# A change to a kernel

A Trainium2 kernel in raw Bass. Each change is traced through the code before it is run; then its result is given, and at the end why.

## The inputs

From the reference program:

~~~python
kernel_name = 'mk_flamingo_gated_d1_seqx_r8_361fb1'
~~~

The reference program's inputs, by name, type and shape:

~~~text
x: float32 [8, 128, 512]
ctx_4096: float32 [8, 128, 512]
mask_BxSxS2_bk0: bool [8, 128, 128]
g_xattn: float32 [1]
g_ffn: float32 [1]
L0_xattn_position_bias: float32 [32, 128, 128]
L0_xattn_ln_weight: float32 [512]
L0_xattn_w_q: float32 [4096, 512]
L0_xattn_w_k: float32 [4096, 512]
L0_xattn_w_v: float32 [4096, 512]
L0_xattn_w_out: float32 [512, 4096]
L0_ffn_W_base: float32 [512, 512]
L0_ffn_b_base: float32 [512]
L0_ffn_W_router: float32 [8, 512]
L0_ffn_A: float32 [8, 16, 512]
L0_ffn_B: float32 [8, 512, 16]
~~~

## The kernel

This version passes the check below. Parts that the changes do not touch are left out, as marked.

~~~python
from contextlib import ExitStack
import concourse.bass as bass
from concourse import mybir
F32 = mybir.dt.float32
F32R = mybir.dt.float32r
U8 = mybir.dt.uint8
U32 = mybir.dt.uint32
ALU = mybir.AluOpType
ACT = mybir.ActivationFunctionType
AX = mybir.AxisListType
P = 128
B = 8
D = 512
DC = D // P
H = 32
HALF = B // 2
W = HALF * P
PAIRS = H // 2
STEPS = 4 * PAIRS
E = 8
R = 16
ER = E * R
EPS = 1e-5
SCALING = 32 / R
MASKED = 1e30
def flamingo_block(nc, x, ctx_t, mask, gates, bias, ln_w, w_qk, w_v, w_o, w_base, w_lora, w_up, b_base, out):
    stack = ExitStack()
    with stack:
        def sb(name, shape, dt=F32):
            return stack.enter_context(nc.sbuf_tensor(name, shape, dt))
        def sem(name):
            return stack.enter_context(nc.semaphore(name))
# ... lines 33 to 38 left out
        v_hi = sb("v_hi", [P, B, 2 * P], F32R)
        v_lo = sb("v_lo", [P, B, 2 * P], F32R)
        at_hi = sb("at_hi", [P, 4, W], F32R)
        at_lo = sb("at_lo", [P, 4, W], F32R)
# ... lines 43 to 47 left out
        wv_hi = sb("wv_hi", [P, DC, 2 * P], F32R)
        wv_lo = sb("wv_lo", [P, DC, 2 * P], F32R)
        wo_hi = sb("wo_hi", [P, 2, D], F32R)
        wo_lo = sb("wo_lo", [P, 2, D], F32R)
        q_hi = sb("q_hi", [P, W], F32R)
        q_lo = sb("q_lo", [P, W], F32R)
        k_hi = sb("k_hi", [P, W], F32R)
        k_lo = sb("k_lo", [P, W], F32R)
        sc = sb("sc", [P, W])
        pr = sb("pr", [P, W])
        pt_hi = sb("pt_hi", [P, W], F32R)
        pt_lo = sb("pt_lo", [P, W], F32R)
        bias_sb = sb("bias_sb", [P, 2, P])
        bm = sb("bm", [P, HALF, P])
        mask8 = sb("mask8", [P, B, P], U8)
        mneg = sb("mneg", [P, B, P])
        allowed = sb("allowed", [P, B])
        ident = sb("ident", [P, P])
# ... lines 66 to 81 left out
        top = sb("top", [P, HALF, 8])
        top_i = sb("top_i", [P, HALF, 8], U32)
        top_f = sb("top_f", [P, HALF, 2])
        tw = sb("tw", [P, HALF, 2])
        hot = sb("hot", [P, 2, HALF, E])
        comb = sb("comb", [P, HALF, E])
        bb = sb("bb", [P, D])
        ps_q, ps_k, ps_s, ps_t, ps_v, ps_a, ps_o0, ps_o1 = [
            stack.enter_context(nc.psum_tensor(f"ps_{n}", [P, W], F32))
            for n in ("q", "k", "s", "t", "v", "a", "o0", "o1")]
        ps_o = [ps_o0, ps_o1]
        ps_x = [[ps_s, ps_t, ps_o0, ps_o1],
                [ps_a, ps_t, ps_o0, ps_o1]]
        ps_x1 = [ps_t, ps_q, ps_s, ps_v, ps_t, ps_o1, ps_t, ps_o1]
        ps_lora = [ps_k, ps_q]
        ps_base = [ps_s, ps_v, ps_a, ps_o0]
        x_in = [sem("x_in0"), sem("x_in1")]
        ctx_in = [sem("ctx_in0"), sem("ctx_in1")]
        mask_in, small_in, bb_in = sem("mask_in"), sem("small_in"), sem("bb_in")
        wqk_in = [sem("wqk_in0"), sem("wqk_in1")]
        wv_in, wo_in, bias_in = sem("wv_in"), sem("wo_in"), sem("bias_in")
        lora_in, base_in, up_in = sem("lora_in"), sem("base_in"), sem("up_in")
# ... lines 104 to 107 left out
        xr_used, xt_hi_ok, xt_lo_ok = sem("xr_used"), sem("xt_hi_ok"), sem("xt_lo_ok")
        ct_hi_ok, ct_lo_ok = sem("ct_hi_ok"), sem("ct_lo_ok")
        wqk_hi_ok = [sem("wqk_hi_ok0"), sem("wqk_hi_ok1")]
        wqk_lo_ok = [sem("wqk_lo_ok0"), sem("wqk_lo_ok1")]
        wv_hi_ok, wv_lo_ok, wo_hi_ok, wo_lo_ok = sem("wv_hi_ok"), sem("wv_lo_ok"), sem("wo_hi_ok"), sem("wo_lo_ok")
        q_ps, k_ps, s_ps, t_ps, v_ps, a_ps, o_ps = [sem(n) for n in ("q_ps", "k_ps", "s_ps", "t_ps", "v_ps", "a_ps", "o_ps")]
        q_hi_ok, q_lo_ok, k_hi_ok, k_lo_ok = [sem(n) for n in ("q_hi_ok", "q_lo_ok", "k_hi_ok", "k_lo_ok")]
        pt_hi_ok, pt_lo_ok, v_hi_ok, v_lo_ok = [sem(n) for n in ("pt_hi_ok", "pt_lo_ok", "v_hi_ok", "v_lo_ok")]
        at_hi_ok, at_lo_ok = sem("at_hi_ok"), sem("at_lo_ok")
        bm_ok, biased, nmax_ok, exp_ok, inv_ok, pr_ok, acc_ok = [
            sem(n) for n in ("bm_ok", "biased", "nmax_ok", "exp_ok", "inv_ok", "pr_ok", "acc_ok")]
        bn1_ok, mv1_ok, rstd1_ok, x1n_ok = [sem(n) for n in ("bn1_ok", "mv1_ok", "rstd1_ok", "x1n_ok")]
        x1t_ps, x1t_hi_ok, x1t_lo_ok = sem("x1t_ps"), sem("x1t_hi_ok"), sem("x1t_lo_ok")
        bg_ok, x1b_ok = sem("bg_ok"), sem("x1b_ok")
        ffn_hi_ok, ffn_lo_ok = sem("ffn_hi_ok"), sem("ffn_lo_ok")
        lora_ps, base_ps, route, lexp_ok, hw_ok = [sem(n) for n in ("lora_ps", "base_ps", "route", "lexp_ok", "hw_ok")]
        hwt_ps, hwt_hi_ok, hwt_lo_ok, y_ps, y_ok = [sem(n) for n in ("hwt_ps", "hwt_hi_ok", "hwt_lo_ok", "y_ps", "y_ok")]
        ctx_raw = res[:, :, :].rearrange("p b d -> p (b d)").rearrange("p (h c n) -> p h c n", h=2, c=DC)
        xr_buf = [sc[:, :], pr[:, :], raw_o[:, 0:D], raw_o[:, D:2 * D]]
        base_hi = wqk_hi[:, :, :].rearrange("p h n -> p (h n)").rearrange("p (c n) -> p c n", c=DC)
        base_lo = wqk_lo[:, :, :].rearrange("p h n -> p (h n)").rearrange("p (c n) -> p c n", c=DC)
        LW = ER + E
        lora_hi = wv_hi[:, :, :].rearrange("p c n -> p (c n)")[:, 0:DC * LW].rearrange("p (c n) -> p c n", c=DC)
        lora_lo = wv_lo[:, :, :].rearrange("p c n -> p (c n)")[:, 0:DC * LW].rearrange("p (c n) -> p c n", c=DC)
        up_hi, up_lo = q_hi, q_lo
        hw = bm
        ROUTE_SHIFTED = 4
        ROUTE_STEPS = 24
        def wqk(w, hp, which, c):
            at = (which * DC + c) * P
            return w[:, hp, at:at + P]
        def three_passes(pe, dst, pairs, first=True, last=True):
            n, total = 0, 3 * len(pairs)
            for (l_hi, l_lo), (r_hi, r_lo) in pairs:
                for a, b in ((l_hi, r_hi), (l_hi, r_lo), (l_lo, r_hi)):
                    mm = pe.matmul(dst, a, b, start=first and n == 0, stop=last and n == total - 1)
                    n += 1
            return mm
        def batches(i):
            return (2 * i, 2 * i + 1)
        block = stack.enter_context(nc.Block())
        @block.sync
        def _(sp):
            sp.dma_start(acc[:, 0:HALF, :], x[:, 0:HALF, :]).then_inc(x_in[0], 16)
            sp.dma_start(raw_v[:, :], w_v[0, :, :]).then_inc(wv_in, 16)
            sp.dma_start(acc[:, HALF:B, :], x[:, HALF:B, :]).then_inc(x_in[1], 16)
            sp.dma_start(raw_qk[:, 0, :], w_qk[0, :, :]).then_inc(wqk_in[0], 16)
            sp.dma_start(raw_qk[:, 1, :], w_qk[1, :, :]).then_inc(wqk_in[1], 16)
            sp.dma_start(mask8[:, :, :], mask).then_inc(mask_in, 16)
            sp.dma_start(bias_sb[:, :, :], bias[0, :, :, :]).then_inc(bias_in, 16)
            sp.dma_start(bb[:, :], b_base).then_inc(bb_in, 16)
            sp.wait_ge(xr_used, B)
            sp.dma_start(raw_o[:, :], w_o[0, :, :]).then_inc(wo_in, 16)
            with sp.Fori(0, PAIRS - 1) as i:
                sp.wait_ge(wv_lo_ok, i + 1)
                sp.dma_start(raw_v[:, :], w_v[i + 1, :, :]).then_inc(wv_in, 16)
                for hp in range(2):
                    sp.wait_ge(wqk_lo_ok[hp], i + 1)
                    sp.dma_start(raw_qk[:, hp, :], w_qk[2 * i + (2 + hp), :, :]).then_inc(wqk_in[hp], 16)
                sp.wait_ge(wo_lo_ok, i + 1)
                sp.dma_start(raw_o[:, :], w_o[i + 1, :, :]).then_inc(wo_in, 16)
                sp.wait_ge(bm_ok, 4 * i + 4)
                sp.dma_start(bias_sb[:, :, :], bias[i + 1, :, :, :]).then_inc(bias_in, 16)
            sp.wait_ge(wv_lo_ok, PAIRS)
            sp.dma_start(raw_v[:, 0:DC * LW], w_lora).then_inc(lora_in, 16)
            sp.wait_ge(wqk_lo_ok[0], PAIRS)
            sp.wait_ge(wqk_lo_ok[1], PAIRS)
            sp.dma_start(raw_qk[:, :, :].rearrange("p h n -> p (h n)"), w_base).then_inc(base_in, 16)
            sp.wait_ge(wo_lo_ok, PAIRS)
            sp.dma_start(raw_o[:, 0:D], w_up).then_inc(up_in, 16)
            for t in range(B):
                sp.wait_ge(y_ok, t + 1)
                sp.dma_start(out[:, t, :], res[:, t, :]).then_inc(stored, 16)
            sp.wait_ge(stored, 16 * B)
        @block.gpsimd
        def _(pool):
            pool.memset(ident[:, :], 0.0).then_inc(ident_zero, 1)
            pool.wait_ge(ident_zero, 1)
            pool.affine_select(out=ident[:, :], in_=ident[:, :], compare_op=ALU.not_equal, fill=1.0,
                               base=0, pattern=[[-1, P]], channel_multiplier=1).then_inc(ident_ok, 1)
            for e in range(E):
                pool.memset(expert[:, e:e + 1], float(e)).then_inc(consts_ok, 1)
            pool.memset(half_pow[:, :, :], -0.5).then_inc(consts_ok, 1)
            pool.wait_ge(consts_ok, E + 1)
            steps = [0]
            def link(op):
                op.then_inc(pool_chain, 1)
                steps[0] += 1
                pool.wait_ge(pool_chain, steps[0])
            for h in range(2):
                own = slice(HALF * h, HALF * h + HALF)
                pool.wait_ge(mv_ok, HALF * h + HALF)
                mean, var = mv[:, own, 0], mv[:, own, 1]
                link(pool.tensor_scalar(scales[:, 0, own], var, EPS, 0.0, ALU.add, ALU.add))
                link(pool.tensor_scalar(scales[:, 1, own], scales[:, 0, own], EPS, 0.0, ALU.mult, ALU.add))
                link(pool.tensor_tensor(scales[:, 1, own], scales[:, 1, own], var, ALU.add))
                link(pool.tensor_tensor(scales[:, :, own], scales[:, :, own], half_pow[:, :, :], ALU.pow))
                link(pool.tensor_tensor(shift[:, own], mean, scales[:, 1, own], ALU.mult))
                pool.tensor_scalar(shift[:, own], shift[:, own], -1.0, 0.0, ALU.mult, ALU.add).then_inc(scales_ok, 1)
            pool.wait_ge(mask_in, 16)
            pool.tensor_scalar(mneg[:, :, :], mask8[:, :, :], -1.0, MASKED, ALU.add, ALU.mult).then_inc(mneg_ok, 1)
            pool.wait_ge(mneg_ok, 1)
            def mask_step(s, j, g):
                if j == 0:
                    pool.wait_ge(bias_in, 16 * g + 16)
                own = slice(HALF * (j // 2), HALF * (j // 2) + HALF)
                head_bias = bias_sb[:, j % 2:j % 2 + 1, :].to_broadcast([P, HALF, P])
                pool.tensor_tensor(bm[:, :, :], head_bias, mneg[:, own, :], ALU.add).then_inc(bm_ok, 1)
            mask_step(0, 0, 0)
            pool.wait_ge(biased, 1)
            mask_step(1, 1, 0)
            with pool.Fori(0, PAIRS - 1) as i:
                for n, (j, g) in enumerate(((2, i), (3, i), (0, i + 1), (1, i + 1))):
                    s = 4 * i + (2 + n)
                    pool.wait_ge(biased, s)
                    mask_step(s, j, g)
            for s in range(STEPS - 2, STEPS):
                pool.wait_ge(biased, s)
                mask_step(s, s % 4, PAIRS - 1)
            for h in range(2):
                own = slice(HALF * h, HALF * h + HALF)
                pool.wait_ge(mv1_ok, HALF * h + HALF)
                link(pool.tensor_scalar(scales[:, 0, own], mv[:, own, 1], EPS, 0.0, ALU.add, ALU.add))
                pool.tensor_tensor(scales[:, 0, own], scales[:, 0, own], half_pow[:, 0, :], ALU.pow).then_inc(rstd1_ok, 1)
                if h == 0:
                    pool.wait_ge(bg_ok, 1)
                pool.wait_ge(x1n_ok, HALF * h + HALF)
                for t in range(HALF * h, HALF * h + HALF):
                    pool.tensor_tensor(acc[:, t, :], acc[:, t, :], bb[:, :], ALU.add).then_inc(x1b_ok, 1)
        @block.scalar
        def _(act):
# ... lines 239 to 242 left out
            def ctx_part(h):
                act.wait_ge(ctx_in[h], 16)
                act.activation(ct_hi[:, :, W * h:W * h + W], ctx_raw[:, h, :, :], ACT.Copy).then_inc(ct_hi_ok, 1)
            def split_wqk(hp, g):
                act.wait_ge(wqk_in[hp], 16 * g + 16)
                act.activation(wqk_hi[:, hp, :], raw_qk[:, hp, :], ACT.Copy).then_inc(wqk_hi_ok[hp], 1)
            def split_wv(g):
                act.wait_ge(wv_in, 16 * g + 16)
                act.activation(wv_hi[:, :, :], raw_v[:, :], ACT.Copy).then_inc(wv_hi_ok, 1)
            def split_wo(g):
                act.wait_ge(wo_in, 16 * g + 16)
                act.activation(wo_hi[:, :, :], raw_o[:, :], ACT.Copy).then_inc(wo_hi_ok, 1)
            def split_q(s):
                act.wait_ge(q_ps, s + 1)
                act.activation(q_hi[:, :], ps_q[:, :], ACT.Copy).then_inc(q_hi_ok, 1)
            def split_k(s):
                act.wait_ge(k_ps, s + 1)
                act.activation(k_hi[:, :], ps_k[:, :], ACT.Copy).then_inc(k_hi_ok, 1)
            def split_v(u, i):
                act.wait_ge(v_ps, u + 1)
                act.activation(v_hi[:, 2 * i:2 * i + 2, :], ps_v[:, :], ACT.Copy).then_inc(v_hi_ok, 1)
            def scale_tokens(h):
                act.wait_ge(scales_ok, h + 1)
                for t in range(HALF * h, HALF * h + HALF):
                    if h == 1:
                        act.wait_ge(xr_used, t - HALF + 1)
                    act.activation(xr_buf[t % HALF], acc[:, t, :], ACT.Identity, bias=shift[:, t:t + 1],
                                   scale=scales[:, 1, t:t + 1]).then_inc(xr_ok, 1)
            def token_hi(h):
                act.wait_ge(xr_used, HALF * h + HALF)
                for c in range(DC):
                    act.activation(xt_hi[:, c, W * h:W * h + W], ps_x[h][c][:, :], ACT.Copy,
                                   scale=lnw[:, c:c + 1]).then_inc(xt_hi_ok, 1)
# ... lines 276 to 290 left out
            def slot(s, j, g, qk=True, v=True):
                if j == 2 and v:
                    act.wait_ge(v_ps, s + 2)
                    split_wv(g + 1)
                act.wait_ge(nmax_ok, s + 1)
                for k in range(HALF):
                    own = slice(P * k, P * k + P)
                    last = act.activation(pr[:, own], sc[:, own], ACT.Exp, bias=nmax[:, k:k + 1], accum_out=sums[:, k:k + 1])
                last.then_inc(exp_ok, 1)
                if qk:
                    split_q(s + 1)
                if j == 2:
                    split_wo(g)
                if qk:
                    split_k(s + 1)
                act.wait_ge(t_ps, s + 1)
                act.activation(pt_hi[:, :], ps_t[:, :], ACT.Copy).then_inc(pt_hi_ok, 1)
                if j >= 2 and v:
                    split_wqk(j - 2, g + 1)
                if v:
                    split_v(s + 2, (j + 2) % 4)
                act.wait_ge(a_ps, s + 1)
                act.activation(at_hi[:, j, :], ps_a[:, :], ACT.Copy).then_inc(at_hi_ok, 1)
            slot(0, 0, 0)
            slot(1, 1, 0)
            with act.Fori(0, PAIRS - 1) as i:
                slot(4 * i + 2, 2, i)
                slot(4 * i + 3, 3, i)
                slot(4 * i + 4, 0, i + 1)
                slot(4 * i + 5, 1, i + 1)
            act.wait_ge(lora_in, 16)
            act.activation(lora_hi, raw_v[:, 0:DC * LW], ACT.Copy).then_inc(ffn_hi_ok, 1)
            slot(STEPS - 2, 2, PAIRS - 1, v=False)
            act.wait_ge(base_in, 16)
            act.activation(base_hi, raw_qk[:, :, :].rearrange("p h n -> p (h n)"), ACT.Copy).then_inc(ffn_hi_ok, 1)
            slot(STEPS - 1, 3, PAIRS - 1, qk=False, v=False)
            act.wait_ge(up_in, 16)
            act.activation(up_hi[:, :], raw_o[:, 0:D], ACT.Copy).then_inc(ffn_hi_ok, 1)
            def x1_hi(h):
                for t in range(HALF * h, HALF * h + HALF):
                    act.wait_ge(x1t_ps, t + 1)
                    act.activation(xt_hi[:, :, P * t:P * t + P], ps_x1[t][:, :], ACT.Copy).then_inc(x1t_hi_ok, 1)
            def router_exp(h):
                act.wait_ge(route, ROUTE_STEPS * h + ROUTE_SHIFTED)
                act.activation(lg[:, :, :], lg[:, :, :], ACT.Exp).then_inc(lexp_ok, 1)
            def hwt_hi(h):
                act.wait_ge(hwt_ps, h + 1)
                act.activation(pt_hi[:, :], ps_t[:, :], ACT.Copy).then_inc(hwt_hi_ok, 1)
            x1_hi(0)
            router_exp(0)
            x1_hi(1)
            hwt_hi(0)
            router_exp(1)
            hwt_hi(1)
        @block.vector
        def _(ve):
            def lo(dst, src, hi):
                return ve.tensor_tensor(dst, src, hi.bitcast(F32), ALU.subtract)
            def moments(batch_range, bn_sem, mv_sem):
                for t in batch_range:
                    ve.bn_stats(stats[:, t, :], acc[:, t, :]).then_inc(bn_sem, 1)
                for t in batch_range:
                    ve.wait_ge(bn_sem, t + 1)
                    ve.bn_aggr(mv[:, t, :], stats[:, t, :]).then_inc(mv_sem, 1)
            def start_sum(h):
                ve.wait_ge(tanh_ok, 1)
                ve.wait_ge(xr_ok, HALF * h + HALF)
                for t in range(HALF * h, HALF * h + HALF):
                    ve.tensor_scalar(res[:, t, :], acc[:, t, :], mv[:, t, 0:1], scales[:, 0, t:t + 1],
                                     ALU.subtract, ALU.mult).then_inc(ln_ok, 1)
                for t in range(HALF * h, HALF * h + HALF):
                    ve.wait_ge(ln_ok, t + 1)
                    ve.scalar_tensor_tensor(acc[:, t, :], res[:, t, :], tg[:, 0:1], acc[:, t, :],
                                            ALU.mult, ALU.add).then_inc(acc_ok, 1)
            def ctx_part(h):
                ve.wait_ge(ct_hi_ok, h + 1)
                lo(ct_lo[:, :, W * h:W * h + W], ctx_raw[:, h, :, :], ct_hi[:, :, W * h:W * h + W]).then_inc(ct_lo_ok, 1)
            def split_wqk(hp, g):
                ve.wait_ge(wqk_hi_ok[hp], g + 1)
                lo(wqk_lo[:, hp, :], raw_qk[:, hp, :], wqk_hi[:, hp, :]).then_inc(wqk_lo_ok[hp], 1)
            def split_wv(g):
                ve.wait_ge(wv_hi_ok, g + 1)
                lo(wv_lo[:, :, :], raw_v[:, :].rearrange("p (c n) -> p c n", c=DC), wv_hi[:, :, :]).then_inc(wv_lo_ok, 1)
            def split_wo(g):
                ve.wait_ge(wo_hi_ok, g + 1)
                lo(wo_lo[:, :, :], raw_o[:, :].rearrange("p (c n) -> p c n", c=2), wo_hi[:, :, :]).then_inc(wo_lo_ok, 1)
            def split_q(s):
                ve.wait_ge(q_hi_ok, s + 1)
                lo(q_lo[:, :], ps_q[:, :], q_hi[:, :]).then_inc(q_lo_ok, 1)
            def split_k(s):
                ve.wait_ge(k_hi_ok, s + 1)
                lo(k_lo[:, :], ps_k[:, :], k_hi[:, :]).then_inc(k_lo_ok, 1)
            def split_v(u, i):
                ve.wait_ge(v_hi_ok, u + 1)
                own = slice(2 * i, 2 * i + 2)
                lo(v_lo[:, own, :], ps_v[:, :].rearrange("p (b n) -> p b n", b=2), v_hi[:, own, :]).then_inc(v_lo_ok, 1)
            def token_lo(h):
                for c in range(DC):
                    ve.wait_ge(xt_hi_ok, DC * h + c + 1)
                    own = slice(W * h, W * h + W)
                    ve.scalar_tensor_tensor(xt_lo[:, c, own], ps_x[h][c][:, :], lnw[:, c:c + 1],
                                            xt_hi[:, c, own].bitcast(F32), ALU.mult, ALU.subtract).then_inc(xt_lo_ok, 1)
            def accumulate(w, i):
                for n, t in enumerate(batches(i)):
                    ve.wait_ge(o_ps, 2 * w + (n + 1))
                    ve.scalar_tensor_tensor(acc[:, t, :], ps_o[n][:, :], tg[:, 0:1], acc[:, t, :],
                                            ALU.mult, ALU.add).then_inc(acc_ok, 1)
# ... lines 398 to 413 left out
            ve.tensor_reduce(allowed[:, :], mask8[:, :, :], AX.X, ALU.max).then_inc(allowed_ok, 1)
            token_lo(1)
            ve.wait_ge(allowed_ok, 1)
            def slot(s, j, g, qk=True, v=True, o=True, while_exp=None, while_pt=None, after_pt=None):
                ve.wait_ge(s_ps, s + 1)
                ve.wait_ge(bm_ok, s + 1)
                ve.tensor_tensor(sc[:, :], ps_s[:, :], bm[:, :, :].rearrange("p b k -> p (b k)"), ALU.add).then_inc(biased, 1)
                ve.wait_ge(biased, s + 1)
                ve.tensor_reduce(nmax[:, :], sc[:, :].rearrange("p (b k) -> p b k", b=HALF), AX.X, ALU.max,
                                 negate=True).then_inc(nmax_ok, 1)
                if j == 2 and v:
                    split_wv(g + 1)
                if while_exp:
                    while_exp()
                ve.wait_ge(exp_ok, s + 1)
                ve.reciprocal(rinv[:, :], sums[:, :]).then_inc(inv_ok, 1)
                ve.wait_ge(inv_ok, s + 1)
                for k in range(HALF):
                    own = slice(P * k, P * k + P)
                    t = HALF * (j // 2) + k
                    last = ve.tensor_scalar(pr[:, own], pr[:, own], rinv[:, k:k + 1], allowed[:, t:t + 1],
                                            ALU.mult, ALU.mult)
                last.then_inc(pr_ok, 1)
                if qk:
                    split_q(s + 1)
                if j == 2:
                    split_wo(g)
                if qk:
                    split_k(s + 1)
                if while_pt:
                    while_pt()
                ve.wait_ge(pt_hi_ok, s + 1)
                lo(pt_lo[:, :], ps_t[:, :], pt_hi[:, :]).then_inc(pt_lo_ok, 1)
                if after_pt:
                    after_pt()
                if j >= 2 and v:
                    split_wqk(j - 2, g + 1)
                if v:
                    split_v(s + 2, (j + 2) % 4)
                ve.wait_ge(at_hi_ok, s + 1)
                lo(at_lo[:, j, :], ps_a[:, :], at_hi[:, j, :]).then_inc(at_lo_ok, 1)
                if o:
                    accumulate(s - 2, (j + 2) % 4)
            slot(0, 0, 0, o=False)
            start_sum(0)
            slot(1, 1, 0, o=False)
            start_sum(1)
# ... lines 461 to 466 left out
            ve.wait_ge(ffn_hi_ok, 1)
            lo(lora_lo, raw_v[:, 0:DC * LW].rearrange("p (c n) -> p c n", c=DC), lora_hi).then_inc(ffn_lo_ok, 1)
            accumulate(STEPS - 3, 1)
            ve.wait_ge(acc_ok, B + 2 * (STEPS - 2))
# ... lines 471 to 473 left out
            def center1(h):
                ve.wait_ge(rstd1_ok, h + 1)
                for t in range(HALF * h, HALF * h + HALF):
                    ve.tensor_scalar(res[:, t, :], acc[:, t, :], mv[:, t, 0:1], scales[:, 0, t:t + 1],
                                     ALU.subtract, ALU.mult).then_inc(x1n_ok, 1)
            def x1_lo(h):
                for t in range(HALF * h, HALF * h + HALF):
                    ve.wait_ge(x1t_hi_ok, t + 1)
                    own = slice(P * t, P * t + P)
                    lo(xt_lo[:, :, own], ps_x1[t][:, :].rearrange("p (c n) -> p c n", c=DC),
                       xt_hi[:, :, own]).then_inc(x1t_lo_ok, 1)
            steps = [0]
            def link(op, wait=True):
                op.then_inc(route, 1)
                steps[0] += 1
                if wait:
                    ve.wait_ge(route, steps[0])
            def spread(ap, n):
                return ap.unsqueeze(2).to_broadcast([P, HALF, n])
# ... lines 493 to 522 left out
                    hidden = ps_lora[n][:, 0:2 * LW].rearrange("p (b n) -> p b n", b=2)[:, :, 0:ER]
                    weight = comb[:, 2 * n:2 * n + 2, :].unsqueeze(3).to_broadcast([P, 2, E, R])
                    ve.tensor_tensor(hw[:, 2 * n:2 * n + 2, :].rearrange("p b (e r) -> p b e r", e=E),
                                     hidden.rearrange("p b (e r) -> p b e r", e=E), weight, ALU.mult).then_inc(hw_ok, 1)
            def hwt_lo(h):
                ve.wait_ge(hwt_hi_ok, h + 1)
                lo(pt_lo[:, :], ps_t[:, :], pt_hi[:, :]).then_inc(hwt_lo_ok, 1)
            def finish(h):
                for t in range(HALF * h, HALF * h + HALF):
                    ve.wait_ge(y_ps, t + 1)
                    ve.wait_ge(x1b_ok, t + 1)
                    ve.scalar_tensor_tensor(res[:, t, :], ps_base[t % 4][:, :], tg[:, 1:2], acc[:, t, :],
                                            ALU.mult, ALU.add).then_inc(y_ok, 1)
            ve.wait_ge(bb_in, 16)
            ve.tensor_scalar(bb[:, :], bb[:, :], tg[:, 1:2], None, ALU.mult).then_inc(bg_ok, 1)
            center1(0)
            ve.wait_ge(ffn_hi_ok, 3)
            lo(base_lo, raw_qk[:, :, :].rearrange("p h n -> p (h n)").rearrange("p (c n) -> p c n", c=DC), base_hi).then_inc(ffn_lo_ok, 1)
            lo(up_lo[:, :], raw_o[:, 0:D], up_hi[:, :]).then_inc(ffn_lo_ok, 1)
            x1_lo(0)
            accumulate(STEPS - 2, 2)
            accumulate(STEPS - 1, 3)
            ve.wait_ge(acc_ok, B + 2 * STEPS)
            moments(range(HALF, B), bn1_ok, mv1_ok)
            routing(0)
# ... lines 548 to 550 left out
            finish(0)
            routing(1)
            hwt_lo(1)
            finish(1)
        @block.tensor
        def _(pe):
            def project(dst, hp, which, token_hi, token_lo, half):
                own = slice(W * half, W * half + W)
                return three_passes(pe, dst, [((wqk(wqk_hi, hp, which, c), wqk(wqk_lo, hp, which, c)),
                                               (token_hi[:, c, own], token_lo[:, c, own])) for c in range(DC)])
            def queries(j):
                project(ps_q[:, :], j % 2, 0, xt_hi, xt_lo, j // 2).then_inc(q_ps, 1)
            def keys(j):
                project(ps_k[:, :], j % 2, 1, ct_hi, ct_lo, j // 2).then_inc(k_ps, 1)
            def values(i):
                for n, t in enumerate(batches(i)):
                    own = slice(P * t, P * t + P)
                    last = three_passes(pe, ps_v[:, 2 * P * n:2 * P * n + 2 * P],
                                        [((ct_hi[:, c, own], ct_lo[:, c, own]), (wv_hi[:, c, :], wv_lo[:, c, :]))
                                         for c in range(DC)])
                last.then_inc(v_ps, 1)
            def output(i):
                for n, t in enumerate(batches(i)):
                    own = slice(P * (t % HALF), P * (t % HALF) + P)
                    first = 2 * (t // HALF)
                    three_passes(pe, ps_o[n][:, :],
                                 [((at_hi[:, first + hp, own], at_lo[:, first + hp, own]),
                                   (wo_hi[:, hp, :], wo_lo[:, hp, :])) for hp in range(2)]).then_inc(o_ps, 1)
            def first_transposes(h):
                for t in range(HALF * h, HALF * h + HALF):
                    pe.wait_ge(xr_ok, t + 1)
                    for c in range(DC):
                        last = pe.transpose(ps_x[h][c][:, P * (t % HALF):P * (t % HALF) + P],
                                            xr_buf[t % HALF][:, P * c:P * c + P], ident[:, :])
                    last.then_inc(xr_used, 1)
            pe.wait_ge(ct_lo_ok, 1)
            pe.wait_ge(wv_lo_ok, 1)
# ... lines 588 to 591 left out
            values(1)
            pe.wait_ge(wqk_lo_ok[0], 1)
            keys(0)
            pe.wait_ge(xt_lo_ok, DC)
            queries(0)
            first_transposes(1)
            def slot(s, j, g, qk=True, v=True, o=True, start=False, before_attention=None):
                nxt, ahead = (j + 1) % 4, (j + 2) % 4
                pe.wait_ge(q_lo_ok, s + 1)
                pe.wait_ge(k_lo_ok, s + 1)
                for k in range(HALF):
                    own = slice(P * k, P * k + P)
                    last = three_passes(pe, ps_s[:, own], [((q_hi[:, own], q_lo[:, own]), (k_hi[:, own], k_lo[:, own]))])
                last.then_inc(s_ps, 1)
                if qk:
                    if nxt < 2:
                        pe.wait_ge(wqk_lo_ok[nxt], (g + 1 if j == 3 else g) + 1)
                    if start and j == 1:
                        pe.wait_ge(ct_lo_ok, 2)
                        pe.wait_ge(xt_lo_ok, 2 * DC)
                    queries(nxt)
                    keys(nxt)
                if start and j == 0:
                    pe.wait_ge(xt_lo_ok, 2 * DC)
                    pe.wait_ge(ct_lo_ok, 2)
                pe.wait_ge(pr_ok, s + 1)
                for k in range(HALF):
                    own = slice(P * k, P * k + P)
                    last = pe.transpose(ps_t[:, own], pr[:, own], ident[:, :])
                last.then_inc(t_ps, 1)
                if v or j == 2:
                    pe.wait_ge(v_lo_ok, s + 2)
                if v:
                    if ahead == 0:
                        pe.wait_ge(wv_lo_ok, g + 2)
                    values(ahead)
                if before_attention:
                    before_attention()
                pe.wait_ge(pt_lo_ok, s + 1)
                pe.wait_ge(at_lo_ok, s)
                for k in range(HALF):
                    own = slice(P * k, P * k + P)
                    t, hp = HALF * (j // 2) + k, j % 2
                    head = slice(P * hp, P * hp + P)
                    last = three_passes(pe, ps_a[:, own], [((v_hi[:, t, head], v_lo[:, t, head]), (pt_hi[:, own], pt_lo[:, own]))])
                last.then_inc(a_ps, 1)
                if o:
                    if ahead == 0:
                        pe.wait_ge(wo_lo_ok, g + 1)
                    pe.wait_ge(acc_ok, B + 2 * s - 4)
                    output(ahead)
            slot(0, 0, 0, o=False, start=True)
            slot(1, 1, 0, o=False, start=True)
            with pe.Fori(0, PAIRS - 1) as i:
                slot(4 * i + 2, 2, i)
                slot(4 * i + 3, 3, i)
                slot(4 * i + 4, 0, i + 1)
                slot(4 * i + 5, 1, i + 1)
            def output_60():
                pe.wait_ge(wo_lo_ok, PAIRS)
                pe.wait_ge(acc_ok, B + 2 * (STEPS - 4))
                output(0)
            slot(STEPS - 2, 2, PAIRS - 1, v=False, o=False, before_attention=output_60)
            pe.wait_ge(acc_ok, B + 2 * (STEPS - 3))
            output(1)
            slot(STEPS - 1, 3, PAIRS - 1, qk=False, v=False, o=False)
            def x1_transposes(h):
                for t in range(HALF * h, HALF * h + HALF):
                    pe.wait_ge(x1n_ok, t + 1)
                    if t >= HALF + 2:
                        pe.wait_ge(x1t_lo_ok, t - 1)
                    for c in range(DC):
                        last = pe.transpose(ps_x1[t][:, P * c:P * c + P], res[:, t, P * c:P * c + P], ident[:, :])
                    last.then_inc(x1t_ps, 1)
            def tokens(t):
                own = slice(P * t, P * t + P)
                return [(xt_hi[:, c, own], xt_lo[:, c, own]) for c in range(DC)]
            def lora(h):
                for t in range(HALF * h, HALF * h + HALF):
                    pe.wait_ge(x1t_lo_ok, t + 1)
                    n = t % HALF
                    mm = three_passes(pe, ps_lora[n // 2][:, LW * (n % 2):LW * (n % 2) + LW],
                                      [(tok, (lora_hi[:, c, :], lora_lo[:, c, :])) for c, tok in enumerate(tokens(t))])
                    if n % 2:
                        mm.then_inc(lora_ps, 1)
            def base(h):
                for t in range(HALF * h, HALF * h + HALF):
                    if h == 1:
                        pe.wait_ge(y_ok, t - 3)
                    mm = three_passes(pe, ps_base[t % 4][:, :],
                                      [(tok, (base_hi[:, c, :], base_lo[:, c, :])) for c, tok in enumerate(tokens(t))],
                                      last=False)
            def hw_transposes(h):
                pe.wait_ge(hw_ok, 2 * h + 2)
                pe.wait_ge(x1t_lo_ok, 2 * HALF)
                if h == 1:
                    pe.wait_ge(hwt_lo_ok, 1)
                for k in range(HALF):
                    last = pe.transpose(ps_t[:, P * k:P * k + P], hw[:, k, :], ident[:, :])
                last.then_inc(hwt_ps, 1)
            def up(h):
                pe.wait_ge(hwt_lo_ok, h + 1)
                for t in range(HALF * h, HALF * h + HALF):
                    own = slice(P * (t % HALF), P * (t % HALF) + P)
                    three_passes(pe, ps_base[t % 4][:, :], [((pt_hi[:, own], pt_lo[:, own]), (up_hi[:, :], up_lo[:, :]))],
                                 first=False).then_inc(y_ps, 1)
            x1_transposes(0)
            pe.wait_ge(at_lo_ok, STEPS)
            pe.wait_ge(acc_ok, B + 2 * (STEPS - 2))
            output(2)
            pe.wait_ge(acc_ok, B + 2 * (STEPS - 1))
            output(3)
            pe.wait_ge(ffn_lo_ok, 3)
            lora(0)
            pe.wait_ge(acc_ok, B + 2 * STEPS)
            base(0)
            x1_transposes(1)
# ... lines 709 to 720 left out
    def chunks(w, n):
        w = a(w)
        return w.reshape(-1, n, DC, P).transpose(0, 3, 2, 1).reshape(-1, P, DC * n)
# ... lines 724 to 739 left out
def kernel(**inputs):
# ... lines 741 to 745 left out
    for name, array in _layouts(**inputs).items():
        array = np.ascontiguousarray(array)
        arrays[f"in_{name}"] = array
        args[name] = nc.dram_tensor(f"in_{name}", array.shape, mybir.dt.from_np(array.dtype), kind="ExternalInput").ap()
    args["out"] = nc.dram_tensor("out_y", (P, B, D), F32, kind="ExternalOutput").ap()
# ... lines 751 to 754 left out
~~~

## The check

Each version is built for the chip and then run in the instruction-level simulator with its race detector on. The run must end, and the outputs must be finite and agree with the reference within bounds. A version can fail by a data race, a semaphore race, a deadlock, NaN or inf, wrong values, a read of memory that it has not written, or a refusal by the build. The simulator fills memory that was never written with NaN and refuses most reads of bytes that still belong to an earlier tile.

## Change 1, to the kernel above

~~~diff
--- before.py
+++ after.py
@@ -51,12 +51,12 @@
         wo_lo = sb("wo_lo", [P, 2, D], F32R)
         q_hi = sb("q_hi", [P, W], F32R)
         q_lo = sb("q_lo", [P, W], F32R)
-        k_hi = sb("k_hi", [P, W], F32R)
-        k_lo = sb("k_lo", [P, W], F32R)
+        k_hl = sb("k_hl", [P, HALF, 2, P], F32R)
         sc = sb("sc", [P, W])
         pr = sb("pr", [P, W])
-        pt_hi = sb("pt_hi", [P, W], F32R)
-        pt_lo = sb("pt_lo", [P, W], F32R)
+        pt_hl = sb("pt_hl", [P, HALF, 2, P], F32R)
+        at_part = sb("at_part", [P, HALF, P])
+        at_full = sb("at_full", [P, HALF, P])
         bias_sb = sb("bias_sb", [P, 2, P])
         bm = sb("bm", [P, HALF, P])
         mask8 = sb("mask8", [P, B, P], U8)
@@ -85,16 +85,17 @@
         tw = sb("tw", [P, HALF, 2])
         hot = sb("hot", [P, 2, HALF, E])
         comb = sb("comb", [P, HALF, E])
-        bb = sb("bb", [P, D])
-        ps_q, ps_k, ps_s, ps_t, ps_v, ps_a, ps_o0, ps_o1 = [
-            stack.enter_context(nc.psum_tensor(f"ps_{n}", [P, W], F32))
-            for n in ("q", "k", "s", "t", "v", "a", "o0", "o1")]
+        ps_q, ps_k, ps_t, ps_v, ps_o0, ps_o1 = [
+            stack.enter_context(nc.psum_tensor(f"ps_{n}", [P, W], F32)) for n in ("q", "k", "t", "v", "o0", "o1")]
+        ps_w = stack.enter_context(nc.psum_tensor("ps_w", [P, HALF, 2, P], F32))
+        ps_w0 = ps_w[:, 0:2, :, :].rearrange("p b h n -> p (b h n)")
+        ps_w1 = ps_w[:, 2:4, :, :].rearrange("p b h n -> p (b h n)")
         ps_o = [ps_o0, ps_o1]
-        ps_x = [[ps_s, ps_t, ps_o0, ps_o1],
-                [ps_a, ps_t, ps_o0, ps_o1]]
-        ps_x1 = [ps_t, ps_q, ps_s, ps_v, ps_t, ps_o1, ps_t, ps_o1]
+        ps_x = [[ps_w0, ps_t, ps_o0, ps_o1],
+                [ps_w1, ps_t, ps_o0, ps_o1]]
+        ps_x1 = [ps_t, ps_q, ps_w0, ps_v, ps_t, ps_o1, ps_t, ps_o1]
         ps_lora = [ps_k, ps_q]
-        ps_base = [ps_s, ps_v, ps_a, ps_o0]
+        ps_base = [ps_w0, ps_v, ps_w1, ps_o0]
         x_in = [sem("x_in0"), sem("x_in1")]
         ctx_in = [sem("ctx_in0"), sem("ctx_in1")]
         mask_in, small_in, bb_in = sem("mask_in"), sem("small_in"), sem("bb_in")
@@ -113,15 +114,16 @@
         q_ps, k_ps, s_ps, t_ps, v_ps, a_ps, o_ps = [sem(n) for n in ("q_ps", "k_ps", "s_ps", "t_ps", "v_ps", "a_ps", "o_ps")]
         q_hi_ok, q_lo_ok, k_hi_ok, k_lo_ok = [sem(n) for n in ("q_hi_ok", "q_lo_ok", "k_hi_ok", "k_lo_ok")]
         pt_hi_ok, pt_lo_ok, v_hi_ok, v_lo_ok = [sem(n) for n in ("pt_hi_ok", "pt_lo_ok", "v_hi_ok", "v_lo_ok")]
-        at_hi_ok, at_lo_ok = sem("at_hi_ok"), sem("at_lo_ok")
-        bm_ok, biased, nmax_ok, exp_ok, inv_ok, pr_ok, acc_ok = [
-            sem(n) for n in ("bm_ok", "biased", "nmax_ok", "exp_ok", "inv_ok", "pr_ok", "acc_ok")]
+        at_part_ok, at_full_ok, at_hi_ok, at_lo_ok = [sem(n) for n in ("at_part_ok", "at_full_ok", "at_hi_ok", "at_lo_ok")]
+        bm_ok, biased, scored, nmax_ok, exp_ok, inv_ok, pr_ok, acc_ok = [
+            sem(n) for n in ("bm_ok", "biased", "scored", "nmax_ok", "exp_ok", "inv_ok", "pr_ok", "acc_ok")]
         bn1_ok, mv1_ok, rstd1_ok, x1n_ok = [sem(n) for n in ("bn1_ok", "mv1_ok", "rstd1_ok", "x1n_ok")]
         x1t_ps, x1t_hi_ok, x1t_lo_ok = sem("x1t_ps"), sem("x1t_hi_ok"), sem("x1t_lo_ok")
         bg_ok, x1b_ok = sem("bg_ok"), sem("x1b_ok")
         ffn_hi_ok, ffn_lo_ok = sem("ffn_hi_ok"), sem("ffn_lo_ok")
         lora_ps, base_ps, route, lexp_ok, hw_ok = [sem(n) for n in ("lora_ps", "base_ps", "route", "lexp_ok", "hw_ok")]
         hwt_ps, hwt_hi_ok, hwt_lo_ok, y_ps, y_ok = [sem(n) for n in ("hwt_ps", "hwt_hi_ok", "hwt_lo_ok", "y_ps", "y_ok")]
+        bb = sc
         ctx_raw = res[:, :, :].rearrange("p b d -> p (b d)").rearrange("p (h c n) -> p h c n", h=2, c=DC)
         xr_buf = [sc[:, :], pr[:, :], raw_o[:, 0:D], raw_o[:, D:2 * D]]
         base_hi = wqk_hi[:, :, :].rearrange("p h n -> p (h n)").rearrange("p (c n) -> p c n", c=DC)
@@ -143,6 +145,8 @@
                     mm = pe.matmul(dst, a, b, start=first and n == 0, stop=last and n == total - 1)
                     n += 1
             return mm
+        def by_batch(bank):
+            return bank[:, :].rearrange("p (b n) -> p b n", b=HALF)
         def batches(i):
             return (2 * i, 2 * i + 1)
         block = stack.enter_context(nc.Block())
@@ -155,7 +159,6 @@
             sp.dma_start(raw_qk[:, 1, :], w_qk[1, :, :]).then_inc(wqk_in[1], 16)
             sp.dma_start(mask8[:, :, :], mask).then_inc(mask_in, 16)
             sp.dma_start(bias_sb[:, :, :], bias[0, :, :, :]).then_inc(bias_in, 16)
-            sp.dma_start(bb[:, :], b_base).then_inc(bb_in, 16)
             sp.wait_ge(xr_used, B)
             sp.dma_start(raw_o[:, :], w_o[0, :, :]).then_inc(wo_in, 16)
             with sp.Fori(0, PAIRS - 1) as i:
@@ -175,6 +178,8 @@
             sp.dma_start(raw_qk[:, :, :].rearrange("p h n -> p (h n)"), w_base).then_inc(base_in, 16)
             sp.wait_ge(wo_lo_ok, PAIRS)
             sp.dma_start(raw_o[:, 0:D], w_up).then_inc(up_in, 16)
+            sp.wait_ge(exp_ok, STEPS)
+            sp.dma_start(bb[:, :], b_base).then_inc(bb_in, 16)
             for t in range(B):
                 sp.wait_ge(y_ok, t + 1)
                 sp.dma_start(out[:, t, :], res[:, t, :]).then_inc(stored, 16)
@@ -213,17 +218,23 @@
                 own = slice(HALF * (j // 2), HALF * (j // 2) + HALF)
                 head_bias = bias_sb[:, j % 2:j % 2 + 1, :].to_broadcast([P, HALF, P])
                 pool.tensor_tensor(bm[:, :, :], head_bias, mneg[:, own, :], ALU.add).then_inc(bm_ok, 1)
+            def slot(s, j, g, following=True):
+                if following:
+                    pool.wait_ge(biased, s + 1)
+                    mask_step(s + 1, (j + 1) % 4, g + 1 if j == 3 else g)
+                pool.wait_ge(at_hi_ok, s + 1)
+                pool.tensor_tensor(at_lo[:, j, :], at_full[:, :, :].rearrange("p b n -> p (b n)"),
+                                   at_hi[:, j, :].bitcast(F32), ALU.subtract).then_inc(at_lo_ok, 1)
             mask_step(0, 0, 0)
-            pool.wait_ge(biased, 1)
-            mask_step(1, 1, 0)
+            slot(0, 0, 0)
+            slot(1, 1, 0)
             with pool.Fori(0, PAIRS - 1) as i:
-                for n, (j, g) in enumerate(((2, i), (3, i), (0, i + 1), (1, i + 1))):
-                    s = 4 * i + (2 + n)
-                    pool.wait_ge(biased, s)
-                    mask_step(s, j, g)
-            for s in range(STEPS - 2, STEPS):
-                pool.wait_ge(biased, s)
-                mask_step(s, s % 4, PAIRS - 1)
+                slot(4 * i + 2, 2, i)
+                slot(4 * i + 3, 3, i)
+                slot(4 * i + 4, 0, i + 1)
+                slot(4 * i + 5, 1, i + 1)
+            slot(STEPS - 2, 2, PAIRS - 1)
+            slot(STEPS - 1, 3, PAIRS - 1, following=False)
             for h in range(2):
                 own = slice(HALF * h, HALF * h + HALF)
                 pool.wait_ge(mv1_ok, HALF * h + HALF)
@@ -257,7 +268,7 @@
                 act.activation(q_hi[:, :], ps_q[:, :], ACT.Copy).then_inc(q_hi_ok, 1)
             def split_k(s):
                 act.wait_ge(k_ps, s + 1)
-                act.activation(k_hi[:, :], ps_k[:, :], ACT.Copy).then_inc(k_hi_ok, 1)
+                act.activation(k_hl[:, :, 0, :], by_batch(ps_k), ACT.Copy).then_inc(k_hi_ok, 1)
             def split_v(u, i):
                 act.wait_ge(v_ps, u + 1)
                 act.activation(v_hi[:, 2 * i:2 * i + 2, :], ps_v[:, :], ACT.Copy).then_inc(v_hi_ok, 1)
@@ -304,13 +315,15 @@
                 if qk:
                     split_k(s + 1)
                 act.wait_ge(t_ps, s + 1)
-                act.activation(pt_hi[:, :], ps_t[:, :], ACT.Copy).then_inc(pt_hi_ok, 1)
+                act.activation(pt_hl[:, :, 0, :], by_batch(ps_t), ACT.Copy).then_inc(pt_hi_ok, 1)
                 if j >= 2 and v:
                     split_wqk(j - 2, g + 1)
                 if v:
                     split_v(s + 2, (j + 2) % 4)
                 act.wait_ge(a_ps, s + 1)
-                act.activation(at_hi[:, j, :], ps_a[:, :], ACT.Copy).then_inc(at_hi_ok, 1)
+                act.activation(at_part[:, :, :], ps_w[:, :, 1, :], ACT.Copy).then_inc(at_part_ok, 1)
+                act.wait_ge(at_full_ok, s + 1)
+                act.activation(at_hi[:, j, :], at_full[:, :, :], ACT.Copy).then_inc(at_hi_ok, 1)
             slot(0, 0, 0)
             slot(1, 1, 0)
             with act.Fori(0, PAIRS - 1) as i:
@@ -335,7 +348,7 @@
                 act.activation(lg[:, :, :], lg[:, :, :], ACT.Exp).then_inc(lexp_ok, 1)
             def hwt_hi(h):
                 act.wait_ge(hwt_ps, h + 1)
-                act.activation(pt_hi[:, :], ps_t[:, :], ACT.Copy).then_inc(hwt_hi_ok, 1)
+                act.activation(pt_hl[:, :, 0, :], by_batch(ps_t), ACT.Copy).then_inc(hwt_hi_ok, 1)
             x1_hi(0)
             router_exp(0)
             x1_hi(1)
@@ -379,7 +392,7 @@
                 lo(q_lo[:, :], ps_q[:, :], q_hi[:, :]).then_inc(q_lo_ok, 1)
             def split_k(s):
                 ve.wait_ge(k_hi_ok, s + 1)
-                lo(k_lo[:, :], ps_k[:, :], k_hi[:, :]).then_inc(k_lo_ok, 1)
+                lo(k_hl[:, :, 1, :], by_batch(ps_k), k_hl[:, :, 0, :]).then_inc(k_lo_ok, 1)
             def split_v(u, i):
                 ve.wait_ge(v_hi_ok, u + 1)
                 own = slice(2 * i, 2 * i + 2)
@@ -417,8 +430,10 @@
             def slot(s, j, g, qk=True, v=True, o=True, while_exp=None, while_pt=None, after_pt=None):
                 ve.wait_ge(s_ps, s + 1)
                 ve.wait_ge(bm_ok, s + 1)
-                ve.tensor_tensor(sc[:, :], ps_s[:, :], bm[:, :, :].rearrange("p b k -> p (b k)"), ALU.add).then_inc(biased, 1)
+                ve.tensor_tensor(by_batch(sc), ps_w[:, :, 1, :], bm[:, :, :], ALU.add).then_inc(biased, 1)
                 ve.wait_ge(biased, s + 1)
+                ve.tensor_tensor(by_batch(sc), ps_w[:, :, 0, :], by_batch(sc), ALU.add).then_inc(scored, 1)
+                ve.wait_ge(scored, s + 1)
                 ve.tensor_reduce(nmax[:, :], sc[:, :].rearrange("p (b k) -> p b k", b=HALF), AX.X, ALU.max,
                                  negate=True).then_inc(nmax_ok, 1)
                 if j == 2 and v:
@@ -443,15 +458,15 @@
                 if while_pt:
                     while_pt()
                 ve.wait_ge(pt_hi_ok, s + 1)
-                lo(pt_lo[:, :], ps_t[:, :], pt_hi[:, :]).then_inc(pt_lo_ok, 1)
+                lo(pt_hl[:, :, 1, :], by_batch(ps_t), pt_hl[:, :, 0, :]).then_inc(pt_lo_ok, 1)
                 if after_pt:
                     after_pt()
                 if j >= 2 and v:
                     split_wqk(j - 2, g + 1)
                 if v:
                     split_v(s + 2, (j + 2) % 4)
-                ve.wait_ge(at_hi_ok, s + 1)
-                lo(at_lo[:, j, :], ps_a[:, :], at_hi[:, j, :]).then_inc(at_lo_ok, 1)
+                ve.wait_ge(at_part_ok, s + 1)
+                ve.tensor_tensor(at_full[:, :, :], ps_w[:, :, 0, :], at_part[:, :, :], ALU.add).then_inc(at_full_ok, 1)
                 if o:
                     accumulate(s - 2, (j + 2) % 4)
             slot(0, 0, 0, o=False)
@@ -526,16 +541,16 @@
                                      hidden.rearrange("p b (e r) -> p b e r", e=E), weight, ALU.mult).then_inc(hw_ok, 1)
             def hwt_lo(h):
                 ve.wait_ge(hwt_hi_ok, h + 1)
-                lo(pt_lo[:, :], ps_t[:, :], pt_hi[:, :]).then_inc(hwt_lo_ok, 1)
+                lo(pt_hl[:, :, 1, :], by_batch(ps_t), pt_hl[:, :, 0, :]).then_inc(hwt_lo_ok, 1)
             def finish(h):
                 for t in range(HALF * h, HALF * h + HALF):
                     ve.wait_ge(y_ps, t + 1)
                     ve.wait_ge(x1b_ok, t + 1)
                     ve.scalar_tensor_tensor(res[:, t, :], ps_base[t % 4][:, :], tg[:, 1:2], acc[:, t, :],
                                             ALU.mult, ALU.add).then_inc(y_ok, 1)
+            center1(0)
             ve.wait_ge(bb_in, 16)
             ve.tensor_scalar(bb[:, :], bb[:, :], tg[:, 1:2], None, ALU.mult).then_inc(bg_ok, 1)
-            center1(0)
             ve.wait_ge(ffn_hi_ok, 3)
             lo(base_lo, raw_qk[:, :, :].rearrange("p h n -> p (h n)").rearrange("p (c n) -> p c n", c=DC), base_hi).then_inc(ffn_lo_ok, 1)
             lo(up_lo[:, :], raw_o[:, 0:D], up_hi[:, :]).then_inc(ffn_lo_ok, 1)
@@ -554,6 +569,9 @@
             finish(1)
         @block.tensor
         def _(pe):
+            def two_loads(pe, k, a_hi, a_lo, b_hl):
+                pe.matmul(ps_w[:, k, :, :], a_hi, b_hl[:, k, :, :], start=True, stop=False)
+                return pe.matmul(ps_w[:, k, 0, :], a_lo, b_hl[:, k, 0, :], start=False, stop=True)
             def project(dst, hp, which, token_hi, token_lo, half):
                 own = slice(W * half, W * half + W)
                 return three_passes(pe, dst, [((wqk(wqk_hi, hp, which, c), wqk(wqk_lo, hp, which, c)),
@@ -595,13 +613,15 @@
             pe.wait_ge(xt_lo_ok, DC)
             queries(0)
             first_transposes(1)
-            def slot(s, j, g, qk=True, v=True, o=True, start=False, before_attention=None):
+            def slot(s, j, g, qk=True, v=True, o=True, start=False, first=False, before_attention=None):
                 nxt, ahead = (j + 1) % 4, (j + 2) % 4
                 pe.wait_ge(q_lo_ok, s + 1)
                 pe.wait_ge(k_lo_ok, s + 1)
+                if not first:
+                    pe.wait_ge(at_full_ok, s)
                 for k in range(HALF):
                     own = slice(P * k, P * k + P)
-                    last = three_passes(pe, ps_s[:, own], [((q_hi[:, own], q_lo[:, own]), (k_hi[:, own], k_lo[:, own]))])
+                    last = two_loads(pe, k, q_hi[:, own], q_lo[:, own], k_hl)
                 last.then_inc(s_ps, 1)
                 if qk:
                     if nxt < 2:
@@ -628,19 +648,20 @@
                 if before_attention:
                     before_attention()
                 pe.wait_ge(pt_lo_ok, s + 1)
-                pe.wait_ge(at_lo_ok, s)
+                if not first:
+                    pe.wait_ge(at_lo_ok, s)
                 for k in range(HALF):
-                    own = slice(P * k, P * k + P)
                     t, hp = HALF * (j // 2) + k, j % 2
                     head = slice(P * hp, P * hp + P)
-                    last = three_passes(pe, ps_a[:, own], [((v_hi[:, t, head], v_lo[:, t, head]), (pt_hi[:, own], pt_lo[:, own]))])
+                    last = two_loads(pe, k, v_hi[:, t, head], v_lo[:, t, head], pt_hl)
                 last.then_inc(a_ps, 1)
                 if o:
                     if ahead == 0:
                         pe.wait_ge(wo_lo_ok, g + 1)
                     pe.wait_ge(acc_ok, B + 2 * s - 4)
                     output(ahead)
-            slot(0, 0, 0, o=False, start=True)
+            pe.wait_ge(xt_lo_ok, DC + 1)
+            slot(0, 0, 0, o=False, start=True, first=True)
             slot(1, 1, 0, o=False, start=True)
             with pe.Fori(0, PAIRS - 1) as i:
                 slot(4 * i + 2, 2, i)
@@ -649,6 +670,7 @@
                 slot(4 * i + 5, 1, i + 1)
             def output_60():
                 pe.wait_ge(wo_lo_ok, PAIRS)
+                pe.wait_ge(at_lo_ok, STEPS - 2)
                 pe.wait_ge(acc_ok, B + 2 * (STEPS - 4))
                 output(0)
             slot(STEPS - 2, 2, PAIRS - 1, v=False, o=False, before_attention=output_60)
@@ -692,8 +714,8 @@
             def up(h):
                 pe.wait_ge(hwt_lo_ok, h + 1)
                 for t in range(HALF * h, HALF * h + HALF):
-                    own = slice(P * (t % HALF), P * (t % HALF) + P)
-                    three_passes(pe, ps_base[t % 4][:, :], [((pt_hi[:, own], pt_lo[:, own]), (up_hi[:, :], up_lo[:, :]))],
+                    three_passes(pe, ps_base[t % 4][:, :], [((pt_hl[:, t % HALF, 0, :], pt_hl[:, t % HALF, 1, :]),
+                                                             (up_hi[:, :], up_lo[:, :]))],
                                  first=False).then_inc(y_ps, 1)
             x1_transposes(0)
             pe.wait_ge(at_lo_ok, STEPS)
~~~

### Trace

1. The diff, hunk by hunk.
 - SBUF: `k_hi/k_lo` become `k_hl` [P,4,2,128] and `pt_hi/pt_lo` become `pt_hl`, same bytes. `at_part` and `at_full` are new, 2 KiB each. `bb` (2 KiB) is removed, then aliased by `bb = sc`. Net growth is 2 KiB per partition.
 - PSUM: `ps_s`, `ps_a` go; `ps_w` [P,4,2,128] F32 is 4 KiB, two banks. Six others plus two is eight banks. `ps_w0`, `ps_w1` are its bank views in `ps_x`, `ps_x1`, `ps_base`.
 - Semaphores: `at_part_ok`, `at_full_ok`, `scored` are new.
 - Sync: the `bb` load moves after `wait_ge(exp_ok, STEPS)`.
 - Pool: a `slot` does the next mask step and then `at_lo`.
 - Scalar: strided `k_hl`, `pt_hl` writes; `at_part`, then `at_hi` from `at_full`.
 - Vector: two adds into `sc`; `at_full` replaces `at_lo`; `center1(0)` goes before the `bb` scaling.
 - Tensor: `two_loads`, `at_full_ok` waits, an `xt_lo_ok` wait before slot 0, an `at_lo_ok` wait in `output_60`.

2. Arithmetic of `two_loads`. The first matmul writes `ps_w[:, k, :, :]`, 256 fp32 columns, with `start=True`: half 0 is a_hi·b_hi, half 1 is a_hi·b_lo. The second adds a_lo·b_hi to half 0. The sum of halves has the same three products as before. For scores, a is q and b is k, so output rows are queries and columns keys, as before. For attention, a is v and b is pt, also as before.

3. Does `start=True` of k=1 destroy k=0 in the same bank? Each k covers 1 KiB, so k=0,1 share bank 0 of `ps_w` and k=2,3 bank 1. The Trainium skill's PSUM page says `first_mm` clears bits over the whole bank, not data. Group k=0 has issued both matmuls before k=1 starts, and matmuls complete in program order. Its data stays and nothing further is added to it. Within one k, half 1 keeps its written bits and half 0 is added to. `stop=False` on half 1 is not followed, before half 1 is read, by a `stop=True` matmul that writes those columns; `last_mm` has no hardware effect, and hardware allows a synchronised read in the middle of a group. The passing `base` likewise leaves its group open until `up` closes it. Whether the simulator objects to the read of half 1 is not visible in the code.

4. Operand shapes. The moving operand `b_hl[:, k, :, :]` is [P,2,128], contiguous 256 columns, at most 512. `ps_w[:, k, :, :]` is one 1 KiB piece inside one bank. `values` already writes 256 columns. Does a tensor wider than one bank start on a bank boundary? It is allocated after six 2 KiB tensors, so it occupies banks 6 and 7.

5. `by_batch(sc)` evaluates `sc[:, :]` and rearranges to [P,4,128]; `sc` is a handle, and so are `ps_k`, `ps_t`. The score adds: the first has PSUM `ps_w[:, :, 1, :]` and SBUF `bm`; the second has PSUM half 0 and SBUF `sc`. Each has one PSUM input, as the page demands. The in-place second add waits `biased >= s+1` first. The reduce waits `scored >= s+1`. `sc` is F32 and its reader, Exp, waits `nmax_ok`. `sc` overwrite in slot s+1 needs Exp of s finished: vector waited `exp_ok >= s+1` in slot s.

6. `at_full` add: PSUM half 0 and SBUF `at_part`; legal. Pool reads `at_full`, `at_hi`, writes `at_lo`: all SBUF. `at_hi[:, j, :].bitcast(F32)` is [P,512]; `at_full` is rearranged to [P,512]. Pool output is F32R, a rounding dtype, previously written by vector with the same subtract. Scalar writes `at_hi[:, j, :]` [P,512] from [P,4,128]; equal counts, and the earlier code already mixed shapes in `split_v`, whose output is [P,2,256] against [P,512].

7. PSUM collisions on `ps_w`. Scalar reads half 1 after `a_ps`, then `at_part_ok`; vector waits `at_part_ok >= s+1` before reading half 0. These are serial. Vector score reads follow `s_ps`. Tensor attention writes of slot s wait `pr_ok` and `pt_lo_ok >= s+1`, both after vector's score adds, since vector waited `scored`. Tensor score writes of slot s+1 wait `at_full_ok >= s+1`: in `slot(s)` the line is `pe.wait_ge(at_full_ok, s)`, so slot 1 waits 1, slot 62 (say) 62. That covers the scalar read too, because `at_full` follows `at_part_ok`. Slot 0 has no wait, but `ps_w` was used by `first_transposes` as `ps_x[0][0]` and `ps_x[1][0]`.

8. Slot 0 start. `ps_w0` as `ps_x[0][0]` was read by `token_hi(0)` and `token_lo(0)`; `pe.wait_ge(xt_lo_ok, DC)` covers it. `ps_w1` as `ps_x[1][0]` is read in `token_lo(1)` at c=0, which increments to DC+1=5; `pe.wait_ge(xt_lo_ok, DC + 1)` covers it, and that read follows scalar's via `xt_hi_ok`. Does the wait deadlock? `token_lo(1)` stands before vector slot 0, and `first_transposes(1)` is issued by tensor earlier. `token_hi(1)` on scalar lies in left-out lines before `slot(0)`; slot 0 previously waited `2*DC` in mid slot, after `s_ps`, and vector needed `token_lo(1)` before slot 0 anyway. Scalar must have run `token_hi(1)` before `nmax_ok` for that not to depend on slot 0's scores: vector issues `token_lo(1)` ahead of slot 0, so scalar's `token_hi(1)` cannot lie behind slot 0's Exp. No cycle arises.

9. Semaphore cycle per slot. For slot s: tensor scores; vector adds, Exp, normalise; tensor queries and keys; split q, k; transposes; pt; attention; scalar `at_part`; vector `at_full`; scalar `at_hi`; pool `at_lo`. Vector's `accumulate(s-2)` needs `o_ps` of output(s-2), issued by tensor after attention of s. Output(ahead) waits `acc_ok >= B+2s-4`, from accumulates through s-3 at slot s-1. Tensor attention waits `at_lo_ok >= s`; pool produces step s-1 after `at_hi_ok >= s`. Pool first waits `biased >= s+1` for slot s, then does mask step s+1, then waits `at_hi_ok`. In slot s pool is at `at_lo(s)`; vector score s+1 needs `bm_ok >= s+2`, done. Mask step s+2 needs `at_lo(s)` done, which needs nothing later. No cycle.

10. `bm` overwrite. Mask step s+1 waits `biased >= s+1`; in the slots `bm` is read only in the first add, which increments `biased`. Closed. `bias_sb` reload on Sync waits `bm_ok, 4i+4`; group i uses steps 4i..4i+3, so the count is right. The step j==0 waits `bias_in, 16g+16`. In the loop slot j=3, g=i: `mask_step(4i+4, 0, i+1)`, wait 16(i+1)+16. Slot 0, j+1=1, g=0. The last, slot 63, has no following.

11. `at_hi`, `at_lo`, `at_full` reuse. Slot s writes `at_hi[:, j]` while output of s-4+? may read it. `output(ahead)` in slot s covers batches of pair index (s-2)%4: `first = 2*(t//HALF)`, reading `at[0:2]` for outputs 0,1 and `at[2:4]` for 2,3. Slot j=2 issues output(0) and j=3 output(1), both reading at[0],[1], then slot j=0 of the next group issues output(2) and overwrites at[0] after its `a_ps`. Output(1) was issued in the slot before, ahead of attention(j=0) on tensor, so `a_ps` completion implies it is finished. at[1] written at j=1 is later still. At[2] written at j=2 after output(3) in slot j=1; ordered likewise. `at_lo` on pool follows `at_hi_ok`, so transitive. Read readiness: output(0) in slot s (j=2) needs `at_lo` of steps s-2, s-1; the slot waits `at_lo_ok >= s` before attention. `output_60` runs before that wait in slot 62; it now waits `at_lo_ok >= 62`, covering 60 and 61. Without that wait only 61 would be known from slot 61's wait; now covered.

12. `at_full` write at s+1 by vector versus pool's read at s: vector waits `at_part_ok >= s+2`, which follows `a_ps` s+2, which follows tensor's `at_lo_ok >= s+1`. Pool's read of `at_full` is finished. `at_part` write at s+1 follows `at_full_ok >= s+1` waited by scalar.

13. `k_hl` overwrite: scalar `split_k(s+1)` waits `k_ps`, issued by tensor after scores s. `pt_hl` write waits `t_ps >= s+1`, after attention s-1 on tensor's order. `k_hl` half 1 by vector likewise. `ps_t` read by scalar then vector is serial.

14. The tail. `bb = sc` is loaded after `exp_ok >= 64`: `exp_ok` comes with the fourth Exp of each slot, the last reader of `sc`. Does `exp_ok` order the three earlier Exps? They are on the same ScalarE queue, strict FIFO. Vector's last write of `sc` precedes `scored`. `link`-style routing in left-out lines could use `sc` or `pr`; those lines do not show. Sync's DMA is placed before the stores and after `up_in`; `exp_ok` 64 does not depend on `bb`. Vector waits `bb_in >= 16`, multiplies in place; pool waits `bg_ok`. `center1(0)` needs `rstd1_ok >= 1`, which pool issues before its wait for `bg_ok`. No cycle: pool then waits `x1n_ok >= 4`, issued by `center1(0)`. Pool overwrites `acc` afterwards.

15. Does pool reach its tail before vector needs it? Vector's `center1(0)` needs `rstd1_ok`; pool first completes `slot(63)`, waiting `at_hi_ok >= 64`, from scalar after `at_full_ok` 64. Vector issues `at_full` in slot 63, before `center1(0)`. Scalar after that waits `up_in`, independent of `bb`.

16. `x1_transposes(0)` writes `ps_t`, `ps_q`, `ps_w0`, `ps_v` for t=0..3. Each waits `x1n_ok >= t+1`, which follows vector's slot 63 and its `at_full` read of both banks; the queue order plus `x1n_ok` completion covers this, as VectorE is strict FIFO. Scalar's `ps_w` read precedes `at_part_ok`. `ps_t` in slot 63 was read by `pt_lo` earlier on vector. `base` then writes `ps_w0` (t=0), `ps_w1` (t=2); `x1t_lo_ok` for t=2 was waited in `lora(0)`, so `ps_w0` is drained. `up` reads `pt_hl[:, t%4, 0, :]` and half 1, written by `hwt_hi`, `hwt_lo`; 128 columns each, matching the old slices. `hwt_hi(0)` overwrites `pt_hl` after `hwt_ps`, behind slot 63's attention on tensor.

17. `output(2)` after `pe.wait_ge(at_lo_ok, STEPS)`: pool gives 64. `at_lo_ok` and `at_full_ok` each have one incrementing engine. `acc_ok`'s increments are unchanged. The dynamic wait `at_full_ok, s` with s = 4i+2 is like other loop waits.

18. Does pool's `at_lo` share state with vector in `scales`, `acc`? No. SBUF: net 2 KiB growth; the total cannot be formed from the printed lines.

19. Weighing. No fault was met. The riskiest access is tensor's write of scores s+1 into `ps_w` banks that vector and scalar still read; `pe.wait_ge(at_full_ok, s)` closes it, with `pe.wait_ge(xt_lo_ok, DC + 1)` for slot 0. What remains open includes the SBUF total and any use of `sc` or `ps_s` in left-out lines. The forecast is that the version passes.

Verdict before the run: it passes the check (chance of passing: 82 in 100).

### Result

The version passed the check.

## Why change 1 passed

A near version failed with a data race:

~~~text
RaceCondition: Single-core race (core 0)
READ(at_lo) without proper synchronization with prior op WRITE(at_lo) which is Pool instruction #154, but this READ is only synchronized with Pool instructions through #153.
Prior Instruction I-223 :  PL TensorTensor wait:S[at_hi_ok]>=R[Pool_tmp_218] out=[dt.float32r@at_lo_set+512:[[2048, 128], [1, 512]]] in=[dt.float32@at_full_set:[[512, 128], [1, 512]], dt.float32@at_hi_set+512:[[2048, 128], [1, 512]]] op=AluOpType.subtract  update:S[at_lo_ok]++1
[cut]
~~~

From that version to this one:

~~~diff
--- before.py
+++ after.py
@@ -671,4 +671,5 @@
             def output_60():
                 pe.wait_ge(wo_lo_ok, PAIRS)
+                pe.wait_ge(at_lo_ok, STEPS - 2)
                 pe.wait_ge(acc_ok, B + 2 * (STEPS - 4))
                 output(0)
~~~

The easiest place to break was `output_60`. It calls `output(0)`, which reads `at_lo[:, 0, :]` and `at_lo[:, 1, :]`, the residuals of steps 60 and 61. As `before_attention` it runs ahead of slot 62's own `pe.wait_ge(at_lo_ok, s)`. The last such wait already passed is slot 61's, value 61, which covers steps 0 to 60.

Before the change, vector wrote `at_lo`. In slot 61 it did so before its accumulate, so `pe.wait_ge(acc_ok, B + 2 * (STEPS - 4))`, value 8 + 120 = 128, was reached only after step 61's `at_lo`. The write is now on Pool, and `acc_ok` no longer speaks for it. The added `pe.wait_ge(at_lo_ok, STEPS - 2)`, value 62, does.

The near version lacks exactly that line. Its message names Pool's write I-223 at `at_lo_set+512`; with rows of 2048 that is j = 1, which fits step 61 = 4·14 + 5, the loop's last slot. The read is synchronized only through Pool #153, while the write is #154. The message cuts off the reader, but the added wait stands just before `output_60`'s `output(0)`, and slot 62 makes its own wait for 62 right after it, so only that call's matmuls are newly ordered by the line. The deciding rule comes from the code and the message: a read on another engine must be ordered, by its own wait or one passed on to it, behind an increment that shows the write complete. The simulator's pass settles nothing about the chip.

The trace in hindsight. The forecast was right. Step 11 decided it: `output_60` "now waits `at_lo_ok >= 62`, covering 60 and 61", and without it only the count 61 is known. The near message bears this out. Step 19 ranked the `ps_w` score rewrite as riskiest, while the run that failed concerned `at_lo`; no run shows removal of `at_full_ok`. The pass settles, for the simulator, the doubts about the SBUF total, left-out uses of `sc`, and reading half 1 after `stop=False`. Step 4's banks 6 and 7 rested on a guess about the allocator, and step 8's placing of `token_hi(1)` on left-out lines.

To carry over. When a write moves to another engine, list every reader that was ordered through the old engine's other semaphore (here `acc_ok`), and check that each, including a call hoisted ahead of the slot's usual wait, is now ordered behind an increment that shows the new write complete, by its own wait or one passed on to it.
